# A change to a kernel

A Trainium2 kernel in raw Bass. Each change is traced through the code before it is run; then its result is given, and at the end why.

## The inputs

The reference program's inputs, by name, type and shape:

~~~text
x: float32 [64, 64, 128]
ctx_1024: float32 [64, 64, 128]
L0_attn_Wq: bfloat16 [1024, 128]
L0_attn_bq: bfloat16 [1024]
L0_attn_Wk: bfloat16 [1024, 128]
L0_attn_bk: bfloat16 [1024]
L0_attn_Wv: bfloat16 [1024, 128]
L0_attn_bv: bfloat16 [1024]
L0_attn_Wo: bfloat16 [128, 1024]
L0_attn_bo: bfloat16 [128]
L0_xattn_wq_w: float32 [128, 128]
L0_xattn_wq_b: float32 [128]
L0_xattn_wk_w: float32 [128, 128]
L0_xattn_wk_b: float32 [128]
L0_xattn_wv_w: float32 [128, 128]
L0_xattn_wv_b: float32 [128]
L0_xattn_wo_w: float32 [128, 128]
L0_xattn_wo_b: float32 [128]
L0_ffn_ln_gamma: float32 [128]
L0_ffn_ln_beta: float32 [128]
L0_ffn_mu: float32 [128, 16, 16]
L0_ffn_scale: float32 [1]
L0_ffn_w1: float32 [16, 128, 32]
L0_ffn_b1: float32 [16, 32]
L0_ffn_w2: float32 [16, 32, 128]
L0_ffn_b2: float32 [16, 128]
L1_attn_norm_in_w: float32 [128]
L1_attn_conv_w: float32 [128, 1, 4]
L1_attn_conv_b: float32 [128]
L1_attn_Wq: float32 [128, 512]
L1_attn_Wk: float32 [128, 512]
L1_attn_Wv: float32 [128, 512]
L1_attn_Wo: float32 [512, 128]
L1_attn_Wspike: float32 [128, 512]
L1_attn_Wau: float32 [128, 64]
L1_attn_bau: float32 [64]
L1_attn_Wad: float32 [64, 512]
L1_attn_bad: float32 [512]
L1_attn_alpha_spike: float32 [1, 8, 64]
L1_attn_Wbeta: float32 [128, 8]
L1_attn_bbeta: float32 [8]
L1_attn_beta_spike: float32 [1, 8, 64]
L1_attn_head_norm_w: float32 [8, 64]
L1_attn_Wu1: float32 [128, 64]
L1_attn_bu1: float32 [64]
L1_attn_Wu2: float32 [64, 128]
L1_attn_bu2: float32 [128]
L1_attn_ff_norm_w: float32 [128]
L1_attn_Wff1: float32 [128, 512]
L1_attn_Wff3: float32 [128, 512]
L1_attn_Wff2: float32 [512, 128]
L1_ffn_gate_w: float32 [8, 128]
L1_ffn_w1: float32 [8, 128, 512]
L1_ffn_w2: float32 [8, 512, 128]
~~~

## The kernel

This version passes the check below. Parts that the changes do not touch are left out, as marked.

~~~python
from contextlib import ExitStack
import numpy as np
import concourse.bass as bass
from concourse import mybir
ALU = mybir.AluOpType
ACT = mybir.ActivationFunctionType
F32 = mybir.dt.float32
BF16 = mybir.dt.bfloat16
U32 = mybir.dt.uint32
AX_X = mybir.AxisListType.X
ds = bass.ds
P = 128
B, T, D = 64, 64, 128
N = B * T
TT = 2 * T
NT = N // TT
G = 512
# ... lines 18 to 27 left out
        self.nc, self.name, self.stack, self.own = k.nc, name, ExitStack(), []
# ... lines 29 to 37 left out
    def sb(self, name, shape, dt=F32):
        return self.stack.enter_context(self.nc.sbuf_tensor(f"{self.name}_{name}", shape, dt))
# ... lines 40 to 45 left out
def layer_norm(k, call):
# ... lines 47 to 49 left out
    with Stage(k, f"ln{call}") as s:
# ... lines 51 to 53 left out
        mean_ready, centred, squared, var_ready, log_ready, rstd_ready, normed = k.ln_sems
# ... lines 55 to 109 left out
def attention_weights(k, s):
# ... lines 111 to 116 left out
    w.bias = s.sb("qk_bias", [P, 2, NR])
# ... lines 118 to 120 left out
    with Stage(k, "attn_w") as t:
        x_rows = t.sb("x_rows", [P, NT, D])
        rows = t.sb("rows", [P, 4, NR, P], BF16)
        eye = t.sb("eye", [P, P], BF16)
# ... lines 125 to 137 left out
        by_head = lambda ap: ap.rearrange("p (g h c e) -> p c g h e", c=2, h=4, e=AK // 2)
# ... lines 139 to 142 left out
        def _(sync):
# ... lines 144 to 151 left out
            with nc.allow_non_contiguous_dma(reason="biases: 8 KB"):
                for n, name in enumerate(("bq", "bk")):
                    halves = k.a[f"L0_attn_{name}"].rearrange("(g h c e) -> h e g c", h=4, c=2, e=AK // 2)
# ... lines 155 to 215 left out
        def _(dve):
# ... lines 217 to 223 left out
            def split(g):
# ... lines 225 to 247 left out
AH, AK = 16, 64
HP = AH * AK // P
AG = 4
def rope_attention(k):
    nc = k.nc
    with Stage(k, "attn") as s:
# ... lines 254 to 440 left out
        def act_v(act, t, half):
            act.wait_ge(v_made, 2 * t + half + 1)
            act.activation(v[t % 2][:, half * G:(half + 1) * G], k.bank[half][:, :], ACT.Copy).then_inc(v_kept, 1)
# ... lines 444 to 465 left out
        def _(pe):
            for p in range(QT):
                for kind in range(2):
                    for half in range(2):
                        if p or kind:
                            pe.wait_ge(turned, 6 * p + 3 * kind - 2 + 2 * half)
                        pe_project(pe, p, kind, half)
            pe.wait_ge(turned, 6 * QT - 2)
# ... lines 474 to 500 left out
def cross_attention(k):
    nc = k.nc
    with Stage(k, "xattn") as s:
# ... lines 504 to 506 left out
        bias = s.sb("bias", [P, 4])
        bq, o_bias, head_mask = s.sb("bq_scaled", [P, 1]), s.sb("o_bias", [P, 1]), s.sb("head_mask", [P, 4])
        scale = float(XK) ** -0.5
        with Stage(k, "xproj") as t:
            w_rows = t.sb("w_rows", [P, 4, D])
            ctx_g = [t.sb(f"ctx{u}", [P, G]) for u in range(3)]
            (w_loaded, bias_loaded, masked, w_turned, w_kept, ctx_turned, ctx_kept, q_made, k_made, v_made, q_kept, k_kept,
             v_kept, wobv_ready, scaled_ready, ob_ready) = t.sems(
# ... lines 515 to 521 left out
            def _(sync):
                for i, n in enumerate(("wq", "wk", "wv", "wo")):
                    sync.dma_start(w_rows[:, i, :], k.a[f"L0_xattn_{n}_w"]).then_inc(w_loaded, 16)
                with nc.allow_non_contiguous_dma(reason="four columns of biases"):
                    for i, n in enumerate(("wq", "wk", "wv", "wo")):
                        sync.dma_start(bias[:, i:i + 1], column(k.a[f"L0_xattn_{n}_b"])).then_inc(bias_loaded, 16)
# ... lines 528 to 539 left out
            def _(pe):
# ... lines 541 to 547 left out
                def project(g):
# ... lines 549 to 556 left out
                    if g >= 2:
                        pe.wait_ge(v_kept, g - 1)
# ... lines 559 to 571 left out
                nc.tensor.matmul(v_bank[1][:, 0:1], wT[:, 3, :], bias[:, 2:3], start=True, stop=True).then_inc(wobv_ready, 1)
# ... lines 573 to 579 left out
            def _(dve):
# ... lines 581 to 586 left out
                def keep_v(g):
                    dve.wait_ge(v_made, g + 1)
                    dve.tensor_copy(v[:, 4 * g:4 * g + 4, :].rearrange("p n d -> p (n d)"), v_bank[g % 2][:, :]
                                    ).then_inc(v_kept, 1)
# ... lines 591 to 595 left out
                dve.tensor_scalar(bq[:, :], bias[:, 0:1], scale, None, ALU.mult).then_inc(scaled_ready, 1)
                dve.wait_ge(wobv_ready, 1)
                dve.tensor_tensor(o_bias[:, :], v_bank[1][:, 0:1], bias[:, 3:4], ALU.add).then_inc(ob_ready, 1)
# ... lines 599 to 603 left out
            def _(act):
                act.wait_ge(scaled_ready, 1)
                for g in range(NG):
# ... lines 607 to 610 left out
                    act.activation(group(kT, g), k_bank[g % 2][:, :], ACT.Identity, bias=bias[:, 1:2]).then_inc(k_kept, 1)
        ones, wo = s.sb("ones", [P, 32]), s.sb("wo_slots", [P, 4, D])
        kx = [s.sb(f"kx{u}", [P, 4, TT]) for u in range(2)]
        W = 4 * TT // 2
# ... lines 615 to 618 left out
        log_total, inverse = s.sb("log_total", [P, 2, W]), s.sb("inverse", [P, 2, W])
# ... lines 620 to 693 left out
        def dve_shift(dve, t, c):
# ... lines 695 to 699 left out
            dve.tensor_tensor(rows_of(shifted[c]), scores_of(c), top[c][:, :, :].unsqueeze(3).to_broadcast([P, GH, 4, T]),
                              ALU.subtract).then_inc(shift_ready[c], 1)
# ... lines 702 to 708 left out
        def dve_add(dve, t):
            dve.wait_ge(out_ready, t + 1)
            x = k.X[:, t * TT:(t + 1) * TT]
            dve.scalar_tensor_tensor(x, OUT_BANK, o_bias[:, :], x, ALU.add, ALU.add).then_inc(added, 1)
# ... lines 713 to 720 left out
        def pool_spread(pool, t, u):
            if t >= 2:
                pool.wait_ge(scored, t - 1)
            pool.tensor_tensor(kx[u][:, :, :], kT[:, t * TT:(t + 1) * TT].unsqueeze(1).to_broadcast([P, 4, TT]),
                               head_mask[:, :].unsqueeze(2).to_broadcast([P, 4, TT]), ALU.mult).then_inc(kx_ready, 1)
        def act_invert(act, t):
# ... lines 727 to 731 left out
            act.activation(inverse[:, :, :], log_total[:, :, :], ACT.Exp, scale=-1.0).then_inc(inverse_ready, 1)
# ... lines 733 to 761 left out
        def _(dve):
            dve.memset(ones[:, :], 1.0).then_inc(ones_set, 1)
            dve.tensor_tensor(wo[:, :, :], wT[:, 3:4, :].to_broadcast([P, 4, D]),
                              head_mask[:, :].unsqueeze(2).to_broadcast([P, 4, D]), ALU.mult).then_inc(wo_ready, 1)
# ... lines 766 to 776 left out
SLOTS = ME * MS
MG = 4
UNIT_SHIFT = 30
def mixture_inputs(k, s, later):
# ... lines 781 to 784 left out
    with Stage(k, "mixin") as t:
# ... lines 786 to 798 left out
        mean, var, norm, mu_bank = k.bank[0:3], k.bank[3:5], k.bank[5:7], k.bank[7][:, 0:SLOTS]
# ... lines 800 to 802 left out
        def _(sync):
            with nc.allow_non_contiguous_dma(reason="three columns"):
                sync.dma_start(cols[:, 0:1], column(k.a["L0_ffn_ln_gamma"])).then_inc(cols_loaded, 16)
                sync.dma_start(cols[:, 1:2], column(k.a["L0_ffn_ln_beta"])).then_inc(cols_loaded, 16)
                sync.dma_start(cols[:, 2:3], k.a["L0_ffn_scale"].partition_broadcast(P)).then_inc(cols_loaded, 16)
            sync.dma_start(mu[:, :], k.a["L0_ffn_mu"].rearrange("d e s -> d (e s)")).then_inc(mu_loaded, 16)
        @block.tensor
        def _(pe):
# ... lines 811 to 815 left out
            def variance(g):
                pe.wait_ge(squared, g + 1)
# ... lines 818 to 851 left out
        def _(dve):
            dve.memset(unit_bias[:, :], 0.5 * UNIT_SHIFT * float(np.log(2.0))).then_inc(const_ready, 1)
            def centre(g):
                dve.wait_ge(mean_ready, g + 1)
                dve.tensor_tensor(group(f.xn, g), group(k.X, g), mean[g % 3][:, :], ALU.subtract).then_inc(centred, 1)
            def scale(g):
                dve.wait_ge(rstd_ready, g + 1)
                dve.wait_ge(squared, g + 1)
                dve.tensor_tensor(group(f.xn, g), group(f.xn, g), rstd[g % 2][:, :], ALU.mult).then_inc(scaled, 1)
            def floor(g):
# ... lines 862 to 864 left out
                dve.tensor_scalar(n2[g % 2][:, :], norm[g % 2][:, :], float(D), 1e-24, ALU.mult, ALU.max).then_inc(n2_kept, 1)
# ... lines 866 to 885 left out
        def _(act):
            act.preload_act_table_set(LOG_EXP)
            act.wait_ge(const_ready, 1)
            def square(g):
# ... lines 890 to 892 left out
                act.activation(sq[g % 2][:, :], group(f.xn, g), ACT.Square).then_inc(squared, 1)
            def invert(g):
                act.wait_ge(var_ready, g + 1)
                act.activation(log[g % 2][:, :], var[g % 2][:, :], ACT.Ln, bias=k.ln_eps[:, :]).then_inc(log_ready, 1)
# ... lines 897 to 900 left out
            def inverse_norm(g):
# ... lines 902 to 906 left out
                act.activation(inv[g % 2][:, :], log2[g % 2][:, :], ACT.Exp, scale=-0.5, bias=unit_bias[:, :]).then_inc(inv_ready, 1)
            for i in range(NG + 5):
# ... lines 909 to 912 left out
                if i == 4:
# ... lines 914 to 916 left out
                    act.activation(mu_inv[:, :], mu_log[:, :], ACT.Exp, scale=-0.5, bias=unit_bias[:, :]).then_inc(mu_inverted, 1)
# ... lines 918 to 920 left out
def soft_mixture(k):
    nc = k.nc
    with Stage(k, "moe") as s:
# ... lines 924 to 932 left out
        with Stage(k, "route") as r:
# ... lines 934 to 948 left out
            def _(sync):
# ... lines 950 to 957 left out
                for e in range(ME):
                    sync.dma_start(b2[MS * (e % 8):MS * (e % 8 + 1), e // 8, :],
                                   a["L0_ffn_b2"][e, :].partition_broadcast(MS)).then_inc(w_loaded, 16)
# ... lines 961 to 996 left out
            def dve_shift(dve, t):
# ... lines 998 to 1002 left out
                dve.tensor_tensor(sh2[:, :].rearrange("p (h t) -> p h t", t=T), l2,
                                  top2[:, :].unsqueeze(2).to_broadcast([P, 4, T]), ALU.subtract).then_inc(sh2_ready, 1)
            def dve_scale(dve, t):
# ... lines 1006 to 1017 left out
                dve.tensor_tensor(p2[:, :].rearrange("p (h t) -> p h t", t=T),
                                  e2[:, :].rearrange("p (h t) -> p h t", t=T),
                                  inv2[:, :].unsqueeze(2).to_broadcast([P, 4, T]), ALU.mult).then_inc(p2_ready, 1)
# ... lines 1021 to 1138 left out
        def _(dve):
            dve.wait_ge(w_loaded, 16 * (2 + MG + ME))
            def keep(m):
# ... lines 1142 to 1144 left out
                dve.tensor_tensor(slot_out[m % 2][:, :, :, :].rearrange("p b h d -> p b (h d)"),
                                  k.psum[:, 2 + 2 * (m % 2):4 + 2 * (m % 2), :].rearrange("p n (b c) -> p (n b) c", b=2),
                                  b2[:, :, :].rearrange("p h d -> p (h d)").unsqueeze(1).to_broadcast([P, UB, 2 * D]),
                                  ALU.add).then_inc(o_kept, 1)
            def add(m):
                dve.wait_ge(out_ready, m + 1)
                x = k.X[:, m * UB * T:(m + 1) * UB * T]
                dve.tensor_tensor(x, x, k.bank[6 + m % 2][:, 0:UB * T], ALU.add).then_inc(added, 1)
            for m in range(NU):
                keep(m)
                if m >= 1:
                    add(m - 1)
            add(NU - 1)
DH, DK = 8, 64
DP = DH * DK // P
HB = 2 * DP
LEVELS = 6
DECAY, THRESHOLD = 0.9, 0.5
NORM_FLOOR = 2.0 ** -62
def delta_weights(k, s):
    w = Core()
    w.q, w.k, w.v = (s.sb(n, [P, DP * P]) for n in ("wq", "wk", "wv"))
    w.alpha = s.sb("w_alpha", [DK + 1, DP * P])
# ... lines 1168 to 1176 stand in the diff
    return w
def delta_prelude(k, hT, uT, gate, signs, w):
    nc = k.nc
    a = k.a
    with Stage(k, "dpre") as t:
        cols, bau, w_au = t.sb("cols", [P, 6]), t.sb("bau", [DK, 1]), t.sb("w_au", [P, DK])
        w_spike, w_u1, w_u2 = t.sb("w_spike", [P, DP * P]), t.sb("w_u1", [P, DK]), t.sb("w_u2", [DK, D])
        bu1, bu2, rms_eps = t.sb("bu1", [DK, 1]), t.sb("bu2", [P, 1]), t.sb("rms_eps", [P, 1])
        charge = t.sb("charge", [P, T, DP * B])
        early = charge[:, :, :].rearrange("p t c -> p (t c)")
        early = [early[:, n * G:(n + 1) * G] for n in range(14)]
        sq, rstd, xn, conv, log = early[0:3], early[3:6], early[6:9], early[9:12], early[12:14]
        spent = [t.sb(f"spent{u}", [P, DP * B]) for u in range(2)]
        minus_one = t.sb("minus_one", [P, 1])
        spike_cols = t.sb("spike_cols", [P, 3, DP])
        left_cols = t.sb("left_cols", [P, 2, DP])
        (cols_loaded, side_loaded, spike_loaded, rule_loaded, ones_ready, eps_ready, squared, mean_ready, log_ready, rstd_ready, normed,
         taps, first_tap, h_ready, u1_ready, u1_kept, u_ready, u_kept, driven, kept, gate_made, gate_ready, ready, charged,
         spent_ready, signed, split) = t.sems(
            "cols_loaded", "side_loaded", "spike_loaded", "rule_loaded", "ones_ready", "eps_ready", "squared", "mean_ready", "log_ready",
            "rstd_ready", "normed", "taps", "first_tap", "h_ready", "u1_ready", "u1_kept", "u_ready", "u_kept", "driven",
            "kept", "gate_made", "gate_ready", "ready", "charged", "spent_ready", "signed", "split")
        block = t.block()
        mean, u1_bank, u_bank = k.bank[0:2], k.bank[2:4], k.bank[4:6]
        u1 = gate[0:DK, :]
# ... lines 1202 to 1205 left out
        heads = lambda ap: ap.unsqueeze(2).to_broadcast([P, DP, P])
# ... lines 1207 to 1211 left out
        def _(sync):
            with nc.allow_non_contiguous_dma(reason="columns"):
# ... lines 1214 to 1223 left out
                loads = [(w.q[:, :], a["L1_attn_Wq"]), (w.k[:, :], a["L1_attn_Wk"]), (w.v[:, :], a["L1_attn_Wv"]),
                         (w.alpha[0:DK, :], a["L1_attn_Wad"]), (w.beta[:, :], a["L1_attn_Wbeta"]),
                         (w.o[:, :, :], a["L1_attn_Wo"].rearrange("(n p) o -> p n o", p=P)),
                         (w.levels[:, :, :], a["level_masks"]), (w.eye2[:, :], a["eye2"]), (w.head_sum[:, :], a["head_sum"])]
                for dst, src in loads:
                    sync.dma_start(dst, src).then_inc(rule_loaded, 16)
                for c, name in enumerate(("alpha_spike", "beta_spike")):
                    sync.dma_start(spike_cols[:, c, :], a[f"L1_attn_{name}"].rearrange("o (n j) d -> (o j d) n", j=2)
                                   ).then_inc(rule_loaded, 16)
                sync.dma_start(spike_cols[:, 2, :], a["L1_attn_head_norm_w"].rearrange("(n j) d -> (j d) n", j=2)
# ... lines 1234 to 1243 stand in the diff
                if g >= 3:
                    pool.wait_ge(mean_ready, g - 2)
                pool.tensor_tensor(sq[g % 3][:, :], group(k.X, g), group(k.X, g), ALU.mult).then_inc(squared, 1)
            def tap(g):
                pool.wait_ge(normed, g + 1)
                pool.wait_ge(h_ready, g - 2)
                pool.tensor_scalar(conv[g % 3][:, :], xn[g % 3][:, :], cols[:, 5:6], cols[:, 1:2], ALU.mult, ALU.add
                                   ).then_inc(first_tap, 1)
            for g in range(NG):
                square(g)
            pool.wait_ge(cols_loaded, 48)
            for g in range(DVE_TAPS, NG):
                tap(g)
# ... lines 1257 to 1278 stand in the diff
        def _(pe):
            def gate_hidden(g):
                if g >= 2:
                    pe.wait_ge(u1_kept, g - 1)
                nc.tensor.matmul(u1_bank[g % 2][0:DK, :], w_u1[:, :], group(k.X, g), start=True, stop=True
                                 ).then_inc(u1_ready, 1)
            for g in range(NG):
                pe.wait_ge(squared, g + 1)
# ... lines 1287 to 1293 left out
            for g in range(NG):
# ... lines 1295 to 1299 left out
                nc.tensor.matmul(u_bank[g % 2][0:DK, :], w_au[:, :], group(hT, g), start=True, stop=True
# ... lines 1301 to 1316 left out
        def _(act):
            act.preload_act_table_set(LOG_EXP)
            act.wait_ge(eps_ready, 1)
            for g in range(NG):
                act.wait_ge(mean_ready, g + 1)
                act.activation(log[g % 2][:, :], mean[g % 2][:, :], ACT.Ln, bias=rms_eps[:, :]).then_inc(log_ready, 1)
# ... lines 1323 to 1328 left out
            def keep_gate_hidden(g):
                act.wait_ge(u1_ready, g + 1)
                act.activation(group(u1, g), u1_bank[g % 2][0:DK, :], ACT.Silu, bias=bu1[:, :]).then_inc(u1_kept, 1)
            def keep_u(g):
                act.wait_ge(u_ready, g + 1)
                act.activation(group(uT[0:DK, :], g), u_bank[g % 2][0:DK, :], ACT.Silu, bias=bau[:, :]).then_inc(u_kept, 1)
# ... lines 1335 to 1344 left out
            def keep_drive(c, hp):
                act.wait_ge(driven, DP * c + hp + 1)
# ... lines 1347 to 1349 left out
            def open_gate(g):
                act.wait_ge(gate_made, g + 1)
                act.activation(group(gate, g), k.bank[g][:, :], ACT.Sigmoid, bias=bu2[:, :]).then_inc(gate_ready, 1)
# ... lines 1353 to 1356 left out
            for c in range(NCH):
                for n in range(TC):
                    pos = c * TC + n
                    act.wait_ge(charged, pos + 1)
                    act.activation(signs[:, pos, :], charge[:, pos, :], ACT.Sign, bias=minus_one[:, :]).then_inc(signed, 1)
# ... lines 1362 to 1366 left out
        def _(dve):
# ... lines 1368 to 1375 left out
            def convolve(g):
# ... lines 1377 to 1379 left out
                if g < DVE_TAPS:
                    dve.wait_ge(normed, g + 1)
                    dve.tensor_scalar(c, x, cols[:, 5:6], cols[:, 1:2], ALU.mult, ALU.add).then_inc(taps, 1)
# ... lines 1383 to 1386 left out
                for j in (1, 2, 3):
                    if j > 1:
                        dve.wait_ge(taps, n)
                    dve.scalar_tensor_tensor(c[:, :, j:T], x[:, :, 0:T - j], cols[:, 5 - j:6 - j], c[:, :, j:T],
                                             ALU.mult, ALU.add).then_inc(taps, 1)
# ... lines 1392 to 1398 left out
            for pos in range(T):
# ... lines 1400 to 1404 left out
                dve.scalar_tensor_tensor(charge[:, pos, :], spent[1 - u][:, :], -DECAY, charge[:, pos, :],
                                         ALU.mult, ALU.add).then_inc(charged, 1)
                if pos < T - 1:
                    dve.wait_ge(charged, pos + 1)
                    dve.scalar_tensor_tensor(spent[u][:, :], charge[:, pos, :], 2.0 * THRESHOLD, charge[:, pos, :],
                                             ALU.is_gt, ALU.subtract).then_inc(spent_ready, 1)
def delta_rule(k, s, w, hT, uT, gate, signs, yT):
    nc = k.nc
    two = lambda name, shape, dt=F32: [s.sb(f"{name}{u}", shape, dt) for u in range(2)]
    h_t, spikes_t = s.sb("h", [P, TT]), s.sb("spikes_t", [P, DP, TT], BF16)
    push, pairs = s.sb("push", [P, DP, TT]), s.sb("pairs", [P, HB * T])
    kSq, kq, sq = two("kSq", [P, 2, HB * T]), two("kq", [P, 2, HB * T]), s.sb("sq", [P, 2, HB * T])
    alpha, v = two("alpha", [P, HB, T]), two("v", [P, 2, DP, DK])
    blocks = [[alpha[u]] + [s.sb(f"decay{2 ** l}_{u}", [P, HB, T >> l]) for l in range(1, LEVELS - 1)] for u in range(2)]
    kS = [kSq[u][:, 0, :].rearrange("p (n t) -> p n t", t=T) for u in range(2)]
    CT = [s.sb(f"CT{l}", [P, HB, T]) for l in range(LEVELS)]
    Y = [s.sb(f"Y{l}", [P, HB, T]) for l in range(LEVELS - 1)]
    G, GT, PT = two("G", [P, HB, T]), two("GT", [P, HB, T]), two("PT", [P, HB, T])
    RV, W, U = (s.sb(n, [P, HB, T]) for n in ("RV", "W", "U"))
# ... lines 1424 to 1444 stand in the diff
        s.sems(*[f"{name}{l}" for l in range(LEVELS)]) for name in (
            "level_ready", "ct_kept", "pt_kept", "scaled", "kS_scaled", "decays_ready"))
    z_ready, z_kept, g_ready, g_kept, gt_ready, gt_kept = (
        s.sems(*[f"{name}{l}" for l in range(LEVELS - 1)]) for name in (
            "z_ready", "z_kept", "g_ready", "g_kept", "gt_ready", "gt_kept"))
# ... lines 1450 to 1452 left out
    def upto(tile):
        return tile + 1
    def tokens(tile):
        return slice(tile * TT, (tile + 1) * TT)
    def after_first(tile):
        return tile > 0
    def par(tile):
# ... lines 1460 to 1466 stand in the diff
        return ap.rearrange("p (n t) -> p n t", t=T)
    HALVES = [slice(j * DK, (j + 1) * DK) for j in range(2)]
    ZS, RS = slice(0, HB * LR), slice(HB * LR, 2 * HB * LR)
    def half_columns(m, n, r, l, side):
        return m[r, n, :].rearrange("p (c two l) -> p two c l", two=2, l=1 << l)[:, side, :, :]
# ... lines 1472 to 1481 left out
    def _(pe):
        pe.wait_ge(consts, 2)
        pe.wait_ge(zeroed, len(CT) + len(Y))
        def stay(out, lhsT, rhs):
            for r in HALVES:
                last = nc.tensor.matmul(out(r), lhsT(r), rhs(r), start=True, stop=True)
            return last
        def cross(out, lhsT, rhs):
            for j, r in enumerate(HALVES):
                last = nc.tensor.matmul(out(HALVES[1 - j]), lhsT(r), rhs(r), start=True, stop=True)
            return last
        def wide(n):
            return slice(n * T, (n + 1) * T)
        def narrow(n, base=0):
            return slice(base + n * LR, base + (n + 1) * LR)
# ... lines 1497 to 1510 stand in the diff
                pe.wait_ge(v_kept, upto(y) - 1)
            for hp in hps:
                c, hc = slice(hp * TT, (hp + 1) * TT), slice(hp * P, (hp + 1) * P)
                last = nc.tensor.matmul(F0[:, c], w.alpha[:, hc], uT[:, tokens(y)], start=True, stop=True)
            if DP - 1 in hps:
                last.then_inc(logits, 1)
        def project_kq(y, hps):
            if 0 in hps and after_first(y):
                pe.wait_ge(diag_kept, upto(y) - 1)
                pe.wait_ge(pt_kept[0], upto(y) - 1)
            for hp in hps:
                c, hc = slice(hp * TT, (hp + 1) * TT), slice(hp * P, (hp + 1) * P)
                nc.tensor.matmul(F1[:, c], w.k[:, hc], h_t[:, :], start=True, stop=True)
                last = nc.tensor.matmul(F2[:, c], w.q[:, hc], h_t[:, :], start=True, stop=True)
            if DP - 1 in hps:
                last.then_inc(kq_logits, 1)
        def count(y):
            pe.wait_ge(raised, upto(y))
            for hp in range(DP):
                last = nc.tensor.matmul(F0[:, hp * TT:(hp + 1) * TT], w.head_ones[:, :], spikes_t[:, hp, :],
                                        start=True, stop=True)
            last.then_inc(counted, 1)
        def norms(w_, y):
# ... lines 1534 to 1536 left out
            for hp in range(DP):
                last = nc.tensor.matmul(N2[:, hp, :], sq[:, 0, hp * TT:(hp + 1) * TT],
                                        w.head_sum[:, DK - NC // 2:DK + NC // 2], start=True, stop=True)
            last.then_inc(n2_ready, 1)
            nc.tensor.matmul(F1[:, :], w.head_sum[:, :], sq[:, 1, :], start=True, stop=True).then_inc(q2_ready, 1)
        def values(y):
# ... lines 1543 to 1549 left out
            last.then_inc(v_ready, 1)
        def diagonal(y):
            pe.wait_ge(paired, upto(y))
            pe.wait_ge(logq_ready, upto(y))
            nc.tensor.matmul(F1[:, :], w.head_sum[:, :], pairs[:, :], start=True, stop=True).then_inc(diag_ready, 1)
# ... lines 1555 to 1564 left out
        def z_and_level(w_, x, l):
            u = par(x)
            if l == 0:
                pe.wait_ge(g0_made, upto(x))
# ... lines 1569 to 1580 left out
        def g_and_gt(w_, x, l):
            u = par(x)
            pe.wait_ge(z_kept[l], upto(x))
            pe.wait_ge(gt0_made if l == 0 else gt_kept[l - 1], upto(x))
# ... lines 1585 to 1595 left out
        def read_v(w_):
# ... lines 1597 to 1601 left out
            last.then_inc(rv_ready, 1)
        def corrected(w_, y):
# ... lines 1604 to 1606 left out
            pe.wait_ge(rv_kept, upto(w_))
# ... lines 1608 to 1692 left out
    def _(act):
# ... lines 1694 to 1709 left out
        def exp_beta(y):
            act.wait_ge(biased, upto(y))
            act.activation(e_beta[:, :], gate_in[:, :], ACT.Exp, scale=-1.0).then_inc(e_ready, 1)
# ... lines 1713 to 1716 left out
        def exp_norms(y):
            act.wait_ge(logn_ready, upto(y))
            act.activation(norm[:, :, :], log_n[:, :, :], ACT.Exp, scale=0.5).then_inc(norm_ready, 1)
        def log_queries(y):
            act.wait_ge(q2_ready, upto(y))
            act.activation(log_q[:, :], F1[:, :], ACT.Ln, bias=floor[:, :]).then_inc(logq_ready, 1)
        def query_eps(w_, y):
            act.wait_ge(logq_ready, upto(y))
            act.activation(log_q[:, :], log_q[:, :], ACT.Exp, scale=0.5).then_inc(nq_ready, 1)
            act.wait_ge(nq_ready, upto(y))
            if w_ is not None:
                act.wait_ge(floored, upto(w_))
            act.activation(q_eps[par(y)][:, :], log_q[:, :], ACT.Square, scale=RMS_EPS ** 0.5, bias=q_floor[:, :]
                           ).then_inc(q_eps_ready, 1)
# ... lines 1731 to 1734 left out
        def keep_rv(w_):
            act.wait_ge(rv_ready, upto(w_))
            act.activation(flat(RV), E0, ACT.Copy).then_inc(rv_kept, 1)
# ... lines 1738 to 1740 left out
        def square_y(w_):
            act.wait_ge(y_ready, upto(w_))
            act.activation(ysq[:, :], E1, ACT.Square).then_inc(ysq_ready, 1)
# ... lines 1744 to 1796 left out
    def _(pool):
        def scale(x, l):
# ... lines 1799 to 1807 left out
            pool.tensor_tensor(ks, ks, total.unsqueeze(2).to_broadcast([P, HB * (LR >> l), 1 << l]), ALU.mult
                               ).then_inc(kS_scaled[l], 1)
        def push_logits(y):
# ... lines 1811 to 1813 left out
            pool.tensor_tensor(push[:, :, :], spikes_t[:, :, :], w.alpha_spike[:, :].unsqueeze(2).to_broadcast([P, DP, TT]),
                               ALU.mult).then_inc(pushed, 1)
        def pair(y):
            u = par(y)
            pool.wait_ge(kSq_ready, upto(y))
            if after_first(y):
                pool.wait_ge(diag_ready, upto(y) - 1)
            pool.tensor_tensor(pairs[:, :], kSq[u][:, 0, :], kSq[u][:, 1, :], ALU.mult).then_inc(paired, 1)
        def floor_y(w_):
            pool.wait_ge(q_eps_ready, upto(w_))
            pool.wait_ge(ysq_ready, upto(w_))
            pool.tensor_tensor(ysq[:, :], ysq[:, :], q_eps[par(w_)][:, :], ALU.add).then_inc(floored, 1)
# ... lines 1826 to 1832 stand in the diff
            u = par(y)
            eye = w.eye2[:, :].unsqueeze(1).to_broadcast([P, HB, T])
# ... lines 1835 to 1841 stand in the diff
            pair(y)
            scale(y, 0)
            begin_g(y)
            begin_gt(None, y)
        def end(w_):
# ... lines 1847 to 1866 left out
    def _(dve):
# ... lines 1868 to 1873 left out
        eye = w.eye2[:, :].unsqueeze(1).to_broadcast([P, HB, T])
        def stage(y):
            dve.tensor_copy(h_t[:, :], hT[:, tokens(y)]).then_inc(h_staged, 1)
        def raise_logits(y):
            dve.wait_ge(logits, upto(y))
            dve.wait_ge(pushed, upto(y))
            dve.tensor_tensor(flat(alpha[par(y)]), F0[:, :], push[:, :, :].rearrange("p n t -> p (n t)"), ALU.add
                              ).then_inc(raised, 1)
        def beta_logits(y):
            dve.wait_ge(beta_ready, upto(y))
# ... lines 1884 to 1891 stand in the diff
            dve.wait_ge(sig_ready, upto(y))
            dve.scalar_tensor_tensor(alpha[u][:, :, :], hb(F0), 0.5, alpha[u][:, :, :], ALU.is_lt, ALU.max
                                     ).then_inc(gates_ready, 1)
        def weigh(y):
            u = par(y)
            dve.wait_ge(gates_ready, upto(y))
            dve.wait_ge(kSq_ready, upto(y))
            dve.tensor_tensor(kq[u][:, :, :], kSq[u][:, :, :], flat(alpha[u]).unsqueeze(1).to_broadcast([P, 2, HB * T]), ALU.mult
# ... lines 1900 to 1912 stand in the diff
                                     ).then_inc(denom_ready, 1)
# ... lines 1914 to 1930 stand in the diff
            if w_ is not None:
                dve.wait_ge(y_ready, upto(w_))
            dve.tensor_tensor(PT[par(y)][:, :, :], hb(F1), eye, ALU.mult).then_inc(diag_kept, 1)
        def decays(x, l):
            u = par(x)
# ... lines 1936 to 1941 left out
        def scale(x, l):
# ... lines 1943 to 1949 left out
            dve.tensor_tensor(right, right, pair[:, :, 0].unsqueeze(1).unsqueeze(3).to_broadcast(
                [P, 2, HB * (LR >> l), L]), ALU.mult).then_inc(scaled[l], 1)
        def parts(x, l):
            u, L = par(x), 1 << l
            out = (F2 if l == 0 else LV)[:, :].rearrange("p (w n c l) -> p w n c l", w=2, n=HB, l=L)
            masks = [m[:, l:l + 1, :].rearrange("p o (c l) -> p o c l", l=L) for m in (w.levels, w.minus_levels)]
            return u, out, masks, [P, HB, LR >> l, L]
# ... lines 1957 to 1963 left out
        def keep_pt(x, l):
            u, out, (mask, minus), shape = parts(x, l)
            dve.wait_ge(level_ready[l], upto(x))
            if l == 0:
                dve.wait_ge(diag_kept, upto(x))
# ... lines 1969 to 1986 left out
        def subtract(w_):
            u = par(w_)
            dve.wait_ge(crv_ready, upto(w_))
            dve.tensor_tensor(W[:, :, :].rearrange("p (n b) v -> p n b v", b=2),
                              E1[:, :].rearrange("p (n b v) -> p n b v", b=2, v=DK),
                              v[u][:, :, :, :].rearrange("p b n v -> p n b v"), ALU.add).then_inc(w_ready, 1)
        def normalise_y(w_):
            dve.wait_ge(yinv_ready, upto(w_))
            dve.tensor_tensor(yn[:, :], yinv, E1, ALU.mult).then_inc(yn_ready, 1)
# ... lines 1996 to 2068 left out
def delta_output(k, yT):
    nc = k.nc
    a = k.a
    with Stage(k, "dout") as t:
# ... lines 2073 to 2098 left out
        def _(pool):
            for g in range(NG):
# ... lines 2101 to 2103 left out
                pool.tensor_tensor(sq[g % 3][:, :], group(yT, g), group(yT, g), ALU.mult).then_inc(squared, 1)
        @block.tensor
        def _(pe):
            for g in range(NG):
                pe.wait_ge(squared, g + 1)
# ... lines 2109 to 2137 left out
        def _(act):
            act.preload_act_table_set(LOG_EXP)
            act.wait_ge(eps_ready, 1)
            for g in range(NG):
                act.wait_ge(mean_ready, g + 1)
                act.activation(log[g % 2][:, :], mean[g % 2][:, :], ACT.Ln, bias=rms_eps[:, :]).then_inc(log_ready, 1)
# ... lines 2144 to 2154 left out
        def _(dve):
            dve.memset(rms_eps[:, :], RMS_EPS).then_inc(eps_ready, 1)
            def residual(g):
                dve.tensor_tensor(group(yT, g), group(yT, g), group(k.X, g), ALU.add).then_inc(y1_ready, 1)
# ... lines 2159 to 2164 left out
            def finish(g):
                dve.wait_ge(down_ready, g + 1)
                dve.wait_ge(summed, g + 1)
                dve.tensor_tensor(group(k.X, g), group(k.X, g), down_bank[g % 2][:, :], ALU.add).then_inc(added, 1)
# ... lines 2169 to 2173 left out
            for g in range(NG):
                dve.tensor_tensor(group(k.X, g), group(k.X, g), group(yT, g), ALU.add).then_inc(summed, 1)
# ... lines 2176 to 2195 left out
def context_mlp(k):
    nc = k.nc
    H = BG // 2
    with Stage(k, "cmlp") as s:
# ... lines 2200 to 2206 left out
        def _(dve):
# ... lines 2208 to 2212 left out
            def add(g):
# ... lines 2214 to 2275 left out
def picked_experts(k):
    nc = k.nc
    NU, UB, HU = 8, 8, 16
    with Stage(k, "topk") as s:
# ... lines 2280 to 2319 left out
        def _(pool):
            pool.iota(tokens[:, :], pattern=[[1, T]], base=0, channel_multiplier=0,
                      allow_small_or_imprecise_dtypes=True).then_inc(numbered, 1)
            pool.tensor_copy(eye_bf16[:, :], k.eye[:, :]).then_inc(eye_ready, 1)
            pool.wait_ge(ordered, 2)
            for g in range(NU):
                b = slice(g * UB, (g + 1) * UB)
                pool.wait_ge(hot_ready, g + 1)
                pool.tensor_tensor(scatter[:, b, :], one_hot[:, b, :],
                                   gate[:, b].unsqueeze(2).to_broadcast([P, UB, T]), ALU.mult).then_inc(scatter_ready, 1)
        @block.tensor
        def _(pe):
# ... lines 2332 to 2341 left out
            nc.tensor.transpose(k.bank[2][:, 0:FE], gate_rows[:, :], k.eye[0:FE, 0:FE]).then_inc(gate_turned, 1)
# ... lines 2343 to 2353 left out
            last.then_inc(turned, 1)
# ... lines 2355 to 2443 left out
        def _(dve):
            eye = k.eye[:, :]
            dve.tensor_reduce(is_expert[:, :], eye.rearrange("p (n e) -> p e n", e=FE), AX_X, ALU.add).then_inc(masks_ready, 1)
            dve.tensor_reduce(is_tile[:, :], eye.rearrange("p (n e) -> p n e", e=FE), AX_X, ALU.add).then_inc(masks_ready, 1)
# ... lines 2448 to 2454 left out
            dve.tensor_tensor(shifted[:, :, :], sc, over(top[:, :]), ALU.subtract).then_inc(shift_ready, 1)
            dve.wait_ge(exp_ready, 1)
            dve.tensor_reduce(total[:, :], expd[:, :, :], AX_X, ALU.add).then_inc(total_ready, 1)
# ... lines 2458 to 2461 left out
            dve.wait_ge(turned, 1)
# ... lines 2463 to 2493 left out
            def find(g):
                b = slice(g * UB, (g + 1) * UB)
                dve.tensor_tensor(one_hot[:, b, :], tokens[:, :].unsqueeze(1).to_broadcast([P, UB, T]),
                                  place[:, b].unsqueeze(2).to_broadcast([P, UB, T]), ALU.is_equal).then_inc(hot_ready, 1)
# ... lines 2498 to 2511 left out
            for g in range(HU):
                dve.wait_ge(out_ready, g + 1)
                x = k.X[:, g * 4 * T:(g + 1) * 4 * T]
                dve.tensor_tensor(x, x, k.bank[3 + g % 3][:, 0:4 * T], ALU.add).then_inc(added, 1)
# ... lines 2516 to 2553 left out
def store_tokens(k):
    nc = k.nc
    with Stage(k, "store") as s:
        rows = s.sb("rows", [P, NT, D])
        turned, kept, stored = s.sems("turned", "kept", "stored")
# ... lines 2559 to 2561 left out
        def _(pe):
            for g in range(NG):
# ... lines 2564 to 2566 left out
                last.then_inc(turned, 1)
        @block.vector
        def _(dve):
            for g in range(NG):
                dve.wait_ge(turned, g + 1)
# ... lines 2572 to 2595 left out
def decoder(nc, a, out):
    k = Core()
    k.nc, k.a, k.out = nc, a, out
    with ExitStack() as stack:
        def sb(name, shape, dt=F32):
            return stack.enter_context(nc.sbuf_tensor(name, shape, dt))
        k.X = sb("X", [P, N])
        k.ctx_rows = sb("ctx_rows", [P, NT, D])
        k.eye = sb("eye", [P, P])
# ... lines 2605 to 2608 left out
        k.ln_sems = [stack.enter_context(nc.semaphore(f"ln_{n}")) for n in (
# ... lines 2610 to 2643 left out
~~~

## The check

Each version is built for the chip and then run in the instruction-level simulator with its race detector on. The run must end, and the outputs must be finite and agree with the reference within bounds. A version can fail by a data race, a semaphore race, a deadlock, NaN or inf, wrong values, a read of memory that it has not written, or a refusal by the build. The simulator fills memory that was never written with NaN and refuses most reads of bytes that still belong to an earlier tile.

## Change 1, to the kernel above

~~~diff
--- before.py
+++ after.py
@@ -1168,9 +1168,9 @@
     w.beta = s.sb("w_beta", [P, DH])
     w.o = s.sb("wo", [P, DP, D])
     w.alpha_spike = s.sb("alpha_spike", [P, DP])
-    w.beta_cols = s.sb("beta_cols", [P, DP, 4], BF16)
+    w.beta_cols = s.sb("beta_cols", [P, DP, 2, 4], BF16)
     w.head_ones = s.sb("head_ones_bf16", [P, P], BF16)
-    w.bias = s.sb("bias", [P, DP])
+    w.bias = s.sb("bias", [P, DH])
     w.levels, w.minus_levels = (s.sb(n, [P, LEVELS, T // 2]) for n in ("level_masks", "minus_masks"))
     w.eye2 = s.sb("eye2", [P, T])
     w.head_sum, w.head_mean = s.sb("head_sum", [P, P]), s.sb("head_mean", [P, P])
@@ -1234,10 +1234,7 @@
                                ).then_inc(rule_loaded, 16)
                 sync.dma_start(w.alpha[DK:DK + 1, :], a["L1_attn_bad"].rearrange("(o n) -> o n", o=1)
                                ).then_inc(rule_loaded, 16)
-                for j in range(2):
-                    sync.dma_start(w.bias[j * DK:(j + 1) * DK, :],
-                                   a["L1_attn_bbeta"].rearrange("(n j) -> j n", j=2)[j, :].partition_broadcast(DK)
-                                   ).then_inc(rule_loaded, 16)
+                sync.dma_start(w.bias[:, :], a["L1_attn_bbeta"].partition_broadcast(P)).then_inc(rule_loaded, 16)
         @block.gpsimd
         def _(pool):
             def square(g):
@@ -1257,22 +1254,29 @@
             pool.wait_ge(first_tap, NG - DVE_TAPS)
             pool.memset(uT[DK:DK + 1, :], 1.0).then_inc(ones_ready, 1)
             pool.wait_ge(ones_ready, 1)
-            pool.wait_ge(rule_loaded, 16 * 15)
+            pool.wait_ge(rule_loaded, 16 * 14)
             pool.tensor_copy(w.head_ones[:, :], w.head_sum[:, :])
             pool.tensor_scalar(w.minus_levels[:, :, :], w.levels[:, :, :], -1.0, None, ALU.mult)
             pool.tensor_scalar(w.head_mean[:, :], w.head_sum[:, :], 1.0 / DK, None, ALU.mult)
-            pool.memset(w.beta_cols[:, :, 3], 1.0)
+            halves = [slice(j * DK, (j + 1) * DK) for j in range(2)]
+            for j, r in enumerate(halves):
+                pool.memset(w.beta_cols[halves[1 - j], :, j, :], 0.0)
+                pool.memset(w.beta_cols[r, :, j, 3], 1.0)
             pool.tensor_tensor(w.o[:, :, :], w.o[:, :, :], heads(spike_cols[:, 2, :]), ALU.mult)
             pool.tensor_copy(w.alpha_spike[:, :], spike_cols[:, 0, :]).then_inc(split, 1)
             n = 1
             now = spike_cols[:, 1, :]
             for part in range(3):
                 pool.wait_ge(split, n)
-                pool.tensor_copy(w.beta_cols[:, :, part], now).then_inc(split, 1)
+                for j, r in enumerate(halves):
+                    last = pool.tensor_copy(w.beta_cols[r, :, j, part], now[r, :])
+                last.then_inc(split, 1)
                 n += 1
                 if part < 2:
                     pool.wait_ge(split, n)
-                    pool.tensor_tensor(left_cols[:, part, :], now, w.beta_cols[:, :, part], ALU.subtract).then_inc(split, 1)
+                    for j, r in enumerate(halves):
+                        last = pool.tensor_tensor(left_cols[r, part, :], now[r, :], w.beta_cols[r, :, j, part], ALU.subtract)
+                    last.then_inc(split, 1)
                     n += 1
                     now = left_cols[:, part, :]
         @block.tensor
@@ -1424,21 +1428,21 @@
     ysq, yn = s.sb("ysq", [P, HB * T]), s.sb("yn", [P, HB * T])
     logit, gate_in = s.sb("logit", [P, HB]), s.sb("gate_in", [P, HB])
     e_beta, log_n, norm = s.sb("e_beta", [P, HB]), s.sb("log_n", [P, DP, 2]), s.sb("norm", [P, DP, 2])
-    length, square_n, denominator = s.sb("length", [P, HB]), s.sb("square_n", [P, HB]), s.sb("denom", [P, HB])
+    by_token, square_n, denominator = s.sb("by_token", [P, 2, DP, 2]), s.sb("square_n", [P, DH]), s.sb("denom", [P, DH])
     inverse, strength, active = (s.sb(n, [P, HB]) for n in ("inverse", "strength", "active"))
-    crossed = s.sb("crossed", [P, 2, HB])
+    crossed = s.sb("crossed", [P, 2, DP, 2])
     log_q, q_eps = s.sb("log_q", [P, HB * T]), two("q_eps", [P, HB * T])
     flat = lambda ap: ap[:, :, :].rearrange("p n t -> p (n t)")
     ylog, yinv = flat(RV), flat(W)
     floor, begun, q_floor = s.sb("floor", [P, 1]), s.sb("begun", [P, 1]), s.sb("q_floor", [P, 1])
     (zeroed, consts, h_staged, spikes_staged, logits, beta_ready, sig_ready, counted, pushed, raised, floored, paired, gates_ready, kq_logits, kSq_ready,
      sq_ready, kq_ready, n2_ready, summed, counts_kept, biased, e_ready, logn_ready, norm_ready, length_ready, squared, denom_ready,
-     inverted, strong, turned, logq_ready, nq_ready, q2_ready, q_eps_ready, g0_made, gt0_made, v_ready, v_kept, diag_ready, diag_kept, rv_ready, rv_kept,
+     inverted, strong, turned, straight, logq_ready, nq_ready, q2_ready, q_eps_ready, g0_made, gt0_made, v_ready, v_kept, diag_ready, diag_kept, rv_ready, rv_kept,
      crv_ready, w_ready, u_ready, u_kept, y_ready, ysq_ready, yms_ready, ylog_ready, yinv_ready, yn_ready, out_ready,
      out_kept) = s.sems(
         "zeroed", "consts", "h_staged", "spikes_staged", "logits", "beta_ready", "sig_ready", "counted", "pushed", "raised", "floored", "paired", "gates_ready",
         "kq_logits", "kSq_ready", "sq_ready", "kq_ready", "n2_ready", "summed", "counts_kept", "biased", "e_ready", "logn_ready",
-        "norm_ready", "length_ready", "squared", "denom_ready", "inverted", "strong", "turned", "logq_ready", "nq_ready", "q2_ready", "q_eps_ready", "g0_made",
+        "norm_ready", "length_ready", "squared", "denom_ready", "inverted", "strong", "turned", "straight", "logq_ready", "nq_ready", "q2_ready", "q_eps_ready", "g0_made",
         "gt0_made", "v_ready", "v_kept", "diag_ready", "diag_kept", "rv_ready", "rv_kept", "crv_ready", "w_ready", "u_ready",
         "u_kept", "y_ready", "ysq_ready", "yms_ready", "ylog_ready", "yinv_ready", "yn_ready", "out_ready", "out_kept")
     level_ready, ct_kept, pt_kept, scaled, kS_scaled, decays_ready = (
@@ -1460,7 +1464,7 @@
         return tile % 2
     LV, ZG, GTB, E0, E1, F0, F1, F2 = k.bank
     KQ = k.psum[:, 6:8, :]
-    SUMS = E1[:, 0:5 * HB].rearrange("p (n c) -> p n c", c=5)
+    SUMS = E1[:, 0:5 * DH].rearrange("p (h c) -> p h c", c=5)
     NC = T // 2
     N2 = E0[:, 0:DP * NC].rearrange("p (n c) -> p n c", c=NC)
     def hb(ap):
@@ -1497,14 +1501,10 @@
         def beta_sums(y):
             pe.wait_ge(h_staged, upto(y))
             pe.wait_ge(spikes_staged, upto(y))
-            heads_of = w.beta[:, :].rearrange("p (n j) -> p j n", j=2)
-            for b in range(2):
-                for j, r in enumerate(HALVES):
-                    nc.tensor.matmul(SUMS.rearrange("p (n b) c -> p b n c", b=2)[r, b, :, 0], h_t[:, b * T:(b + 1) * T],
-                                     heads_of[:, j, :], start=True, stop=True)
-            for n in range(HB):
-                last = stay(lambda r: SUMS[r, n, 1:5], lambda r: spikes_t[r, n // 2, (n % 2) * T:(n % 2 + 1) * T],
-                            lambda r: w.beta_cols[r, n // 2, :])
+            nc.tensor.matmul(SUMS[:, :, 0], h_t[:, :], w.beta[:, :], start=True, stop=True)
+            for hp in range(DP):
+                last = nc.tensor.matmul(SUMS[:, 2 * hp:2 * hp + 2, 1:5], spikes_t[:, hp, :], w.beta_cols[:, hp, :, :],
+                                        start=True, stop=True)
             last.then_inc(beta_ready, 1)
         def project_gates(y, hps):
             if 0 in hps and after_first(y):
@@ -1826,7 +1826,7 @@
         def begin_g(y):
             u = par(y)
             eye = w.eye2[:, :].unsqueeze(1).to_broadcast([P, HB, T])
-            pool.wait_ge(strong, upto(y))
+            pool.wait_ge(straight, upto(y))
             pool.tensor_tensor(G[u][:, :, :], eye, strength[:, :].unsqueeze(2).to_broadcast([P, HB, T]), ALU.mult
                                ).then_inc(g0_made, 1)
         def begin_gt(w_, y):
@@ -1835,7 +1835,7 @@
             pool.wait_ge(turned, upto(y))
             if w_ is not None:
                 pool.wait_ge(u_ready, upto(w_))
-            pool.tensor_tensor(GT[u][:, :, :], eye, crossed[:, 1, :].unsqueeze(2).to_broadcast([P, HB, T]), ALU.mult
+            pool.tensor_tensor(GT[u][:, :, :], eye, crossed[:, 1, :, :].rearrange("p n b -> p (n b)").unsqueeze(2).to_broadcast([P, HB, T]), ALU.mult
                                ).then_inc(gt0_made, 1)
         def front(y):
             push_logits(y)
@@ -1884,8 +1884,7 @@
             dve.tensor_reduce(logit[:, :], SUMS[:, :, 0:4], AX_X, ALU.add).then_inc(summed, 1)
             dve.tensor_scalar(active[:, :], SUMS[:, :, 4], 1.0, None, ALU.min).then_inc(counts_kept, 1)
             dve.wait_ge(summed, upto(y))
-            dve.tensor_tensor(gate_in[:, :].rearrange("p (n b) -> p n b", b=2), logit[:, :].rearrange("p (n b) -> p n b", b=2),
-                              w.bias[:, :].unsqueeze(2).to_broadcast([P, DP, 2]), ALU.add).then_inc(biased, 1)
+            dve.tensor_tensor(gate_in[:, :], logit[:, :], w.bias[:, :], ALU.add).then_inc(biased, 1)
         def gates(y):
             u = par(y)
             dve.wait_ge(counted, upto(y))
@@ -1900,13 +1899,11 @@
                               ).then_inc(kq_ready, 1)
         def strengths(y):
             dve.wait_ge(norm_ready, upto(y))
-            by_pair = length[:, :].rearrange("p (n b) -> p n b", b=2)
-            for j, r in enumerate(HALVES):
-                for b in range(2):
-                    last = dve.tensor_scalar(by_pair[r, :, b], norm[HALVES[b], :, j], 1e-6, None, ALU.add)
-            last.then_inc(length_ready, 1)
+            length, by_head = (by_token[:, i, :, :].rearrange("p n j -> p (n j)") for i in range(2))
+            dve.tensor_scalar(length, norm[:, :, :].rearrange("p n j -> p (n j)"), 1e-6, None, ALU.add
+                              ).then_inc(length_ready, 1)
             dve.wait_ge(length_ready, upto(y))
-            dve.tensor_tensor(square_n[:, :], length[:, :], length[:, :], ALU.mult).then_inc(squared, 1)
+            dve.tensor_tensor(square_n[:, :], length, length, ALU.mult).then_inc(squared, 1)
             dve.wait_ge(squared, upto(y))
             dve.wait_ge(e_ready, upto(y))
             dve.scalar_tensor_tensor(denominator[:, :], e_beta[:, :], 1.0, square_n[:, :], ALU.add, ALU.mult
@@ -1914,17 +1911,21 @@
             dve.wait_ge(denom_ready, upto(y))
             dve.reciprocal(inverse[:, :], denominator[:, :]).then_inc(inverted, 1)
             dve.wait_ge(inverted, upto(y))
-            dve.tensor_tensor(strength[:, :], active[:, :], inverse[:, :], ALU.mult).then_inc(strong, 1)
+            dve.tensor_tensor(by_head, active[:, :], inverse[:, :], ALU.mult).then_inc(strong, 1)
             dve.wait_ge(strong, upto(y))
+            for j in range(2):
+                for b in range(2):
+                    last = dve.tensor_copy(crossed[HALVES[1 - j], :, :, b], by_token[HALVES[b], :, :, j])
+            last.then_inc(turned, 1)
+            dve.wait_ge(turned, upto(y))
             for j, r in enumerate(HALVES):
-                dve.tensor_copy(crossed[HALVES[1 - j], 0, :], length[r, :])
-                last = dve.tensor_copy(crossed[HALVES[1 - j], 1, :], strength[r, :])
-            last.then_inc(turned, 1)
+                last = dve.tensor_copy(strength[r, :], crossed[HALVES[1 - j], 1, :, :].rearrange("p n b -> p (n b)"))
+            last.then_inc(straight, 1)
         def keep_v(y):
             dve.wait_ge(v_ready, upto(y))
             dve.wait_ge(turned, upto(y))
             dve.tensor_tensor(v[par(y)][:, :, :, :], F0[:, :].rearrange("p (b n v) -> p b n v", b=2, v=DK),
-                              crossed[:, 0, :].rearrange("p (n b) -> p b n", b=2).unsqueeze(3).to_broadcast([P, 2, DP, DK]),
+                              crossed[:, 0, :, :].rearrange("p n b -> p b n").unsqueeze(3).to_broadcast([P, 2, DP, DK]),
                               ALU.mult).then_inc(v_kept, 1)
         def diagonal(w_, y):
             dve.wait_ge(diag_ready, upto(y))
~~~

### Trace

1. Hunks in order.
- 1168: `w.beta_cols` becomes [P, DP, 2, 4] BF16; `w.bias` becomes [P, DH].
- 1234: two bias DMAs become one broadcast DMA on `rule_loaded`.
- 1257: wait `16 * 14`; pool memsets and copies fill `w.beta_cols` by partition halves; `split` rides on the last of each pair.
- 1424: `length` goes; new `by_token` [P, 2, DP, 2]; `crossed` reshaped; new semaphore `straight`.
- 1460: `SUMS` is E1 viewed as [P, DH, 5].
- 1497: `beta_sums` is one full matmul plus four.
- 1826, 1835: `begin_g` waits on `straight`; `begin_gt` uses a new view of `crossed`.
- 1884: the bias add loses its broadcast.
- 1900, 1914: `strengths` works by token, then copies into `crossed` and `strength`; `keep_v` uses a new view.

2. Constants: DH = 8, DK = 64, DP = 4, HB = 8, TT = 128. DH equals HB, so `logit`, `active`, `inverse`, `e_beta` keep matching shapes. Space growth is tens of bytes per partition.

3. Does `16 * 14` match the loads? Nine in `loads`, two spike columns, `head_norm_w`, `bad`, one bias: 14. The old count was 13 + 2 = 15, which agrees with the old constant. The wait is for the full total, 224.

4. Values in `w.beta_cols`. For j = 0: rows 64..127 of `[:, :, 0, :]` get 0, rows 0..63 get column 3 = 1 and columns 0..2 from the parts. For j = 1 the mirror. Every byte is written once; the memsets and copies touch disjoint bytes (other rows, or column 3 against 0..2).

5. The `split` chain on the pool. n = 1 after the `alpha_spike` copy. Part 0: wait 1, two copies:
`last = pool.tensor_copy(w.beta_cols[r, :, j, part], now[r, :])`, then `last.then_inc(split, 1)`.
The j = 0 copy writes `beta_cols[0:64, :, 0, 0]` and carries no increment; the j = 1 copy writes rows 64..127 and raises `split` to 2. Next: `pool.wait_ge(split, 2)`, then the j = 0 subtract reads `w.beta_cols[0:64, :, 0, 0]`. Part 1 waits 3, reads `left_cols[r, 0, :]`, whose j = 0 writer also has no increment; waits 4; part 2 waits 5 and ends at 6. The counts match the old chain, so nothing hangs.

Is the j = 0 writer covered by the increment of the instruction behind it? The Trainium skill, GPSIMD Engine Reference, states that each Q7 core works through its own 16 partitions and starts the next instruction once it finishes its share, that an instruction completes only when all eight cores signal, idle cores included, and that the hazard is a read of partitions that a different core wrote. Cores 0..3 own rows 0..63: they run copy j = 0 before their part of copy j = 1, and the j = 0 subtract reads those rows on the same cores. Both inputs of each subtract start on the same partition. The old code also signalled on the last of a group: `strengths` on VectorE, and the pool's `w.beta_cols[:, :, 3]` memset with no increment of its own. The wait on the later instruction's completion, with per-core order, covers the earlier one. It is the weakest point so far, since the two instructions cover different partitions.

6. `beta_sums`. First matmul: lhsT `h_t` [128 d, 128 tokens], rhs `w.beta` [128, 8], out `SUMS[:, :, 0]`, 8 columns at step 5, partitions = tokens (b, t). Four more: lhsT `spikes_t[:, hp, :]` BF16 [128, 128], rhs `beta_cols[:, hp]` BF16 [128, 2, 4], out `SUMS[:, 2hp:2hp+2, 1:5]`. hp = 0 writes columns 1..4 and 6..9; hp = 3 writes 31..34 and 36..39. The zeros confine column j to the rows of head 2hp + j. All use `start=True, stop=True` on disjoint columns; the Trainium skill, PSUM — Partial Sum Buffer, states that a first matmul clears bits, not data. The footprint is columns 0..39 of E1 as before, so the left-out waits on E1 guard the same bytes. Head order: the old view `(n j)` gives h = 2n + j, equal to 2hp + j.

7. Bias: `logit[token, h] + bias[token, h]`, with `bbeta` broadcast over partitions, [128, 8] each. Indices agree.

8. Layout of `norm`. `N2[:, hp, :]` has lhsT `sq[:, 0, hp*TT:...]`, so partitions are tokens. The old read `norm[HALVES[b], :, j]` confirms [token, n, j]. Flattened `(n j)` it is head order, matching `e_beta` and `active`. `length` is `by_token[:, 0]`, `by_head` is `by_token[:, 1]`; slices are contiguous. Each same-engine read follows its wait: `length_ready`, `squared`, `denom_ready`, `inverted`, `strong`. Both halves of `by_token` are written before the copies.

9. `crossed`. Old meaning: `crossed[(1-j, t), i, (n b)]` = value of head (n, j), batch b, token t. New: `crossed[HALVES[1-j], i, n, b] = by_token[HALVES[b], i, n, j]`, the same value. The four copies fill both halves and both b. `strength[r_j] = crossed[HALVES[1-j], 1]` gives head (n, j) on half j in `(n b)` order, the old meaning. Single-input copies across halves existed in the old code and have one SBUF input each. `keep_v`'s view `p n b -> p b n` equals the old `(n b) -> b n`.

10. Semaphores per tile. `strong`, `turned`, `straight` rise once per `strengths(y)`: y = 0 gives 1, y = 15 gives 16, y = 31 gives 32. `begin_g` waits `straight` ≥ y + 1, `begin_gt` and `keep_v` wait `turned` ≥ y + 1. Every increment precedes its wait in the same call; in the pool's `front`, `begin_g` comes before `begin_gt` and needs nothing from it. No cycle arises. One semaphore is added; the total cannot be formed from the printed lines.

11. Reuse across tiles.
- `strength(y+1)` overwrites what pool `begin_g(y)` read. The write now comes later in `strengths` than before, so whichever chain covered the old write covers this one; those lines are left out.
- `crossed(y+1)` against pool `begin_gt(y)`: written after `strong`, the same place as before.
- `crossed(y+1)` against the new VectorE read of tile y, which raises `straight`: the write follows `wait_ge(strong, y+2)`, an increment by a later VectorE instruction. The Trainium skill, PSUM — Partial Sum Buffer, states the VectorE queue is strict FIFO. The pool also waits on `straight` before `g0_made`.
- `by_token[:, 0]` of y+1 against the copies of y: `dve.wait_ge(turned, upto(y))` lies between them and closes it.
- `active`, `inverse`: readers and writers unchanged.

12. Weighing. Counts, shapes, layouts and first writes agree, and no fault is certain. The riskiest new access is the j = 0 subtract reading `w.beta_cols[0:64, :, 0, part]`, closed by `pool.wait_ge(split, n)` on the paired copy's increment. Lesser risks are the strided matmul outputs at the build and the added semaphore. The forecast is a pass.

Verdict before the run: it passes the check (chance of passing: 77 in 100).

### Result

The version failed with a data race.

~~~text
RaceCondition: Serialization hazard (Pool instruction with Q7 core 4 writing SBUF partitions 64-79 then Pool instruction with Q7 core 0 writing SBUF partitions 64-79): the earlier instruction is Pool instruction #252 and engine Pool is only synchronized with Pool instructions through #249 when the current instruction issues; two Q7 cores both reading, or both writing, the same 16 SBUF partitions at the same time can corrupt data and hang the Pool engine (seen on trn2 hardware). Make the Pool engine wait for the earlier instruction's completion before it issues the current one.
Earlier instruction:
I-13423 :  PL TensorScalarPtr out=[dt.float32@dr_head_mean_set:[[128, 128], [1, 128]]] in=[dt.float32@dr_head_sum_set:[[128, 128], [1, 128]], 0.015625] op0=AluOpType.mult reverse0=False op1=AluOpType.bypass reverse1=False apply_transpose=False is_tensor_scalar_addr=False is_scalar_tensor_tensor=False is_tensor_tensor_scan=False negate_second_output=False 
Current instruction:
I-13424 :  PL Memset out=[dt.bfloat16@dr_beta_cols_set+2048:[[32, 64], [8, 4], [1, 4]]] mode=Const constant=0 
~~~

## Trying a fix

The message names two Pool writes of partitions 64-79. Instruction #252, the `head_mean` product, spans 128 partitions from 0, so its core 4 holds those rows. The next is `pool.memset(w.beta_cols[halves[1 - j], :, j, :], 0.0)` for j = 0: it starts at partition 64, and cores are counted from there, so core 0 holds them. Pool is synchronized only through #249, and nothing waits between. Step 5 fixed cores 0..3 to rows 0..63 and missed this. The change's half-partition slices set it off; the half copies and subtracts of the `split` chain repeat the slip. A repair must wait at every switch of start, or remove the switches. Full-partition instructions, masked by `head_sum` columns 0 and DK (likely ones on one half each), mend all these places.

~~~diff
--- before.py
+++ after.py
@@ -1191,4 +1191,5 @@
         spike_cols = t.sb("spike_cols", [P, 3, DP])
         left_cols = t.sb("left_cols", [P, 2, DP])
+        beta_parts = t.sb("beta_parts", [P, DP, 4], BF16)
         (cols_loaded, side_loaded, spike_loaded, rule_loaded, ones_ready, eps_ready, squared, mean_ready, log_ready, rstd_ready, normed,
          taps, first_tap, h_ready, u1_ready, u1_kept, u_ready, u_kept, driven, kept, gate_made, gate_ready, ready, charged,
@@ -1259,8 +1260,5 @@
             pool.tensor_scalar(w.minus_levels[:, :, :], w.levels[:, :, :], -1.0, None, ALU.mult)
             pool.tensor_scalar(w.head_mean[:, :], w.head_sum[:, :], 1.0 / DK, None, ALU.mult)
-            halves = [slice(j * DK, (j + 1) * DK) for j in range(2)]
-            for j, r in enumerate(halves):
-                pool.memset(w.beta_cols[halves[1 - j], :, j, :], 0.0)
-                pool.memset(w.beta_cols[r, :, j, 3], 1.0)
+            pool.memset(beta_parts[:, :, 3], 1.0)
             pool.tensor_tensor(w.o[:, :, :], w.o[:, :, :], heads(spike_cols[:, 2, :]), ALU.mult)
             pool.tensor_copy(w.alpha_spike[:, :], spike_cols[:, 0, :]).then_inc(split, 1)
@@ -1269,15 +1267,15 @@
             for part in range(3):
                 pool.wait_ge(split, n)
-                for j, r in enumerate(halves):
-                    last = pool.tensor_copy(w.beta_cols[r, :, j, part], now[r, :])
-                last.then_inc(split, 1)
+                pool.tensor_copy(beta_parts[:, :, part], now).then_inc(split, 1)
                 n += 1
                 if part < 2:
                     pool.wait_ge(split, n)
-                    for j, r in enumerate(halves):
-                        last = pool.tensor_tensor(left_cols[r, part, :], now[r, :], w.beta_cols[r, :, j, part], ALU.subtract)
-                    last.then_inc(split, 1)
+                    pool.tensor_tensor(left_cols[:, part, :], now, beta_parts[:, :, part], ALU.subtract).then_inc(split, 1)
                     n += 1
                     now = left_cols[:, part, :]
+            pool.wait_ge(split, n)
+            for j in range(2):
+                last = pool.tensor_scalar(w.beta_cols[:, :, j, :], beta_parts[:, :, :], w.head_sum[:, j * DK:j * DK + 1], None, ALU.mult)
+            last.then_inc(split, 1)
         @block.tensor
         def _(pe):
~~~

Every instruction from the `head_mean` product on starts at partition 0, so each core keeps its rows. The chain reaches 6, the masked products wait for 6, and the last raises `split` to 7. Multiplying BF16 parts by 1 or 0 is exact. New risks are 32 bytes per partition, the seventh increment against a left-out wait, the assumed mask columns, and a fault in `delta_rule` not yet reached. These are small, so a pass is likely. Chance of passing: 83 in 100.

The patched version passed the check.

The run confirms that the named fault is gone and that the mask columns, guessed from a table that is not printed, hold; it was not run on a chip. The patch cures the fault, at the price of 32 bytes of scratch per partition. "repeat the slip" is false: `pool.wait_ge(split, n)` precedes each pair, whose halves are disjoint, so not "every switch" needs a wait. The other place is likely the two full-partition instructions behind the memsets, the `w.o` multiply and the `alpha_spike` copy.

## Why change 1 failed

The rule that decides is that in a Pool compute instruction the Q7 cores are counted from the start partition of the operand; the message shows it, and two cores must not both read, or both write, the same 16 partitions at once, even in different tensors.

Before the change, the writes to `w.beta_cols` spanned all 128 partitions. The one printed Pool write of this block that starts at 64, `pool.memset(uT[DK:DK + 1, :], 1.0)`, sits between the `first_tap` wait and `pool.wait_ge(ones_ready, 1)`.

The trace in hindsight. Step 4 cleared the memsets because they "touch disjoint bytes" and never looked at their pool neighbours, the `w.head_mean` write before and the `w.o` multiply after. No wait stands between the memsets and that multiply, so it likely repeats the hazard (not run alone).

Step 5 never asked which cores serve an instruction that starts at partition 64: its "Cores 0..3 own rows 0..63" fails there, where cores 0..3 serve rows 64..127. It also took the hazard to be only a read of what a different core wrote, while the message names two writes. Its Pool precedent, the old `w.beta_cols[:, :, 3]` memset, covered all 128 partitions, so it supported nothing about halves.

The printed code held a sign. The `uT[DK:DK + 1, :]` memset is followed at once by `pool.wait_ge(ones_ready, 1)`, although the next pool instructions do not touch `uT`.

The 14 loads of step 3 hold, and so does the `split` count of 6 in step 5; the patched version ends at 7. The access that step 12 named riskiest, the j = 0 subtract, stands behind a wait that the memsets lacked.

To carry over. When a change adds a pool instruction with another start partition than those around it, check the pool instructions on both sides of it, as far as the nearest completion waits. Where two of them give the same 16 partitions to different cores, and both read or both write them, they need a completion wait or an explicit drain in between, or start partitions that give those rows to the same core, even when the tensors differ.
